# A change to a kernel

A Trainium2 kernel in raw Bass. Each change is traced through the code before it is run; then its result is given, and at the end why.

## The inputs

From the reference program:

~~~python
kernel_name = 'mk_macaron_d1_jaxref_r4_3b79d4'
_drawn_inputs = setup_inputs
def setup_inputs(seed: int=0):
    np.random.seed(seed)
    _w = jnp.asarray
    def _L0_attn_setup():
        import jax, jax.numpy as jnp
        import numpy as np
        from jax import lax
        B, T, HID, NH = (4, 512, 256, 16)
        D = HID // NH
        LN_EPS = 1e-05
        NORM_EPS = 1e-06
        key = jax.random.key(seed)
        ks = jax.random.split(key, 3)
        s = 0.02
        return {'x': jax.random.normal(ks[0], (B, T, HID), jnp.float32), 'ln_g': jnp.ones((HID,), jnp.float32), 'ln_b': jnp.zeros((HID,), jnp.float32), 'w_qkvb': jax.random.normal(ks[1], (HID, 4 * HID), jnp.float32) * s, 'b_qkvb': jnp.zeros((4 * HID,), jnp.float32), 'w_out': jax.random.normal(ks[2], (HID, HID), jnp.float32) * s, 'b_out': jnp.zeros((HID,), jnp.float32)}
    _L0_attn_in = _L0_attn_setup()
    def _L0_ffn_setup():
        import jax, jax.numpy as jnp
        import numpy as np
        D_IN, D_HID = (256, 1024)
        def _ternary(key, shape):
            return jax.random.randint(key, shape, -1, 2).astype(jnp.float32)
        def _tlin(x, w, s):
            return jnp.einsum('bsi,oi->bso', x, w) * s
        key = jax.random.key(seed)
        ks = jax.random.split(key, 12)
        inv = lambda fan: 1.0 / np.sqrt(fan).astype(np.float32)
        return {'x': jax.random.normal(ks[0], (4, 512, D_IN), dtype=jnp.float32), 'w1_w': _ternary(ks[1], (D_HID, D_IN)), 'w1_s': jax.random.uniform(ks[2], (D_HID,), dtype=jnp.float32) * inv(D_IN), 'w2_w': _ternary(ks[3], (D_HID, D_IN)), 'w2_s': jax.random.uniform(ks[4], (D_HID,), dtype=jnp.float32) * inv(D_IN), 'h1_w': _ternary(ks[5], (D_HID, D_HID)), 'h1_s': jax.random.uniform(ks[6], (D_HID,), dtype=jnp.float32) * inv(D_HID), 'h2_w': _ternary(ks[7], (D_HID, D_HID)), 'h2_s': jax.random.uniform(ks[8], (D_HID,), dtype=jnp.float32) * inv(D_HID), 'w3_w': _ternary(ks[9], (D_IN, D_HID)), 'w3_s': jax.random.uniform(ks[10], (D_IN,), dtype=jnp.float32) * inv(D_HID)}
    _L0_ffn_in = _L0_ffn_setup()
    _d = {'L0_attn_x': _L0_attn_in['x'], 'L0_attn_ln_g': _L0_attn_in['ln_g'], 'L0_attn_ln_b': _L0_attn_in['ln_b'], 'L0_attn_w_qkvb': _L0_attn_in['w_qkvb'], 'L0_attn_b_qkvb': _L0_attn_in['b_qkvb'], 'L0_attn_w_out': _L0_attn_in['w_out'], 'L0_attn_b_out': _L0_attn_in['b_out'], 'L0_ffn_w1_w': _L0_ffn_in['w1_w'], 'L0_ffn_w1_s': _L0_ffn_in['w1_s'], 'L0_ffn_w2_w': _L0_ffn_in['w2_w'], 'L0_ffn_w2_s': _L0_ffn_in['w2_s'], 'L0_ffn_h1_w': _L0_ffn_in['h1_w'], 'L0_ffn_h1_s': _L0_ffn_in['h1_s'], 'L0_ffn_h2_w': _L0_ffn_in['h2_w'], 'L0_ffn_h2_s': _L0_ffn_in['h2_s'], 'L0_ffn_w3_w': _L0_ffn_in['w3_w'], 'L0_ffn_w3_s': _L0_ffn_in['w3_s']}
    _x0 = _d['L0_attn_x']
    _d['L0_attn_x'] = jax.random.normal(jax.random.fold_in(jax.random.key(seed), 1), (4, 1024, 256), dtype=_x0.dtype)
    del _x0
    return _d
def setup_inputs(seed=0):
    import zlib
    import numpy as np
    out = dict(_drawn_inputs(seed))
    spreads = {'L0_attn_ln_g': (1.0, 0.2),
     'L0_attn_ln_b': (0.0, 0.1),
     'L0_attn_b_qkvb': (0.0, 0.1),
     'L0_attn_b_out': (0.0, 0.1)}
    factors = {}
    for name, (base, spread) in spreads.items():
        noise = np.random.default_rng([zlib.crc32(name.encode()), seed]).standard_normal(out[name].shape)
        drawn = base * np.exp(spread * noise) if base else spread * noise
        out[name] = jnp.asarray(drawn.astype(out[name].dtype))
    for name, factor in factors.items():
        out[name] = (out[name] * factor).astype(out[name].dtype)
    return out
~~~

## The kernel

This version passes the check below. Parts that the changes do not touch are left out, as marked.

~~~python
from contextlib import ExitStack
import concourse.bass as bass
from concourse import mybir
F32 = mybir.dt.float32
F16 = mybir.dt.float16
ALU = mybir.AluOpType
ACT = mybir.ActivationFunctionType
AX = mybir.AxisListType
P = 128
B, T, HID = 4, 1024, 256
NH, D = 16, 16
FF = 1024
LN_EPS = 1e-5
NORM_EPS = 1e-6
KT_IN = HID // P
KT_FF = FF // P
SLAB_T = 128
SLABS = T // SLAB_T
N = B * SLAB_T
C = 16
CH = SLAB_T // C
HP = P // D
QUADS = P // 32
GB = KT_IN * B
GP = GB // 2
ITEMS = GP * CH
RUNS = 2 * ITEMS
COLS = KT_IN * N
HALVES = 2
HCH = CH // HALVES
HRUNS = RUNS // HALVES
RING = 4
PAR = {}
# ... lines 34 to 36 left out
NPAR = sum(n for _, n in PAR.values())
W_AT = {}
for _name, _n in (("w1", KT_IN * FF), ("w2", KT_IN * FF), ("h1", KT_FF * FF), ("h2", KT_FF * FF), ("w3", KT_FF * HID)):
    W_AT[_name] = (sum(n for _, n in W_AT.values()), _n)
W_COLS = sum(n for _, n in W_AT.values())
W_PIECE = 2048
W_PIECES = W_COLS // W_PIECE
W_STAGES = 3
W_DONE = {name: -(-(at + n) // W_PIECE) for name, (at, n) in W_AT.items()}
KK = [(t, t) for t in range(1, C)]
QK = [(t, t + 1) for t in range(C)]
KK_AT = [HRUNS * t * (t - 1) // 2 for t in range(C + 1)]
DOTS = HALVES * (len(KK) + len(QK))
DOT_KK = [h * len(KK) for h in range(HALVES)]
DOT_QK = [HALVES * len(KK) + h * len(QK) for h in range(HALVES)]
PAIR_BUFFERS = 2
L1, L2, L3, LO = 0, 2 * KT_FF, 2 * KT_FF + 4 * KT_FF, 2 * KT_FF + 8 * KT_FF
SLOTS = LO + KT_FF
FFN_BANKS = 4
FFN_S, FFN_V = 4 * KT_FF, KT_IN
FFN_U = FFN_S + FFN_V
UNITS = 3 * KT_FF
ATT_BANKS = 2
PROJ = [2, 3, 0, 1, 6, 7, 4, 5]
ATT_USES = "SSSS" + "VV" + "SSSS" + "V" * DOTS + "VV"
U_PROJ = [0, 1, 2, 3, 6, 7, 8, 9]
U_NORM = 4
U_DOTS = 10
U_OUT = U_DOTS + DOTS
ATT_U = len(ATT_USES)
AV, AS = ATT_USES.count("V"), ATT_USES.count("S")
STEP_KNORM = 1
CHUNK_STEPS = 2 + 2 * (C - 1) + 1
ATT_STEPS = STEP_KNORM + CH * CHUNK_STEPS + 1
TICKS = 2 * SLOTS
E_PROJ = [20, 21, 22, 23, 26, 27, 28, 29]
E_NORM = 25
E_RETR = [36] + [54 + 12 * c for c in range(CH - 1)]
E_STATE = [E_RETR[0] + 16] + [e + 10 for e in E_RETR[1:]]
E_OUT = 165
LN_ATT = dict(sum=0, mean=3, square=5, sq_sum=6, var=9, root=11, apply=15, low=17)
LN_B = dict(sum=30, mean=33, square=36, sq_sum=37, var=40, root=52, apply=63, low=65)
LN_NEXT = dict(sum=101, mean=103, square=112, sq_sum=113, var=118, root=126, apply=138, low=140)
LN_LAST = dict(sum=20, mean=21, square=22, sq_sum=23, var=24, root=26, apply=30, low=30)
LN_SECOND = dict(sum=46, mean=48, square=50, sq_sum=51, var=54, root=60, apply=70, low=80)
BESIDE_B, BESIDE_NEXT = (None, 0, 1), (5, 6, 7)
BOTH, ONE_FIRST, ONE_LAST = (TICKS, 1, 1), (SLOTS, 24, 20), (SLOTS, 1, 31)
def ticks_of(slot, kind):
    slots, head_slots, head_ticks = kind
    def upto(x):
        if x <= head_slots:
            return x * head_ticks // head_slots
        return head_ticks + (x - head_slots) * (TICKS - head_ticks) // (slots - head_slots)
    return range(upto(slot), upto(slot + 1))
def is_zero(v):
    return isinstance(v, int) and v == 0
def reads(who, j):
    return ATT_USES[:j + 1].count(who)
def dots_beside(c):
    if 1 <= c < HCH:
        return range(DOT_KK[1] + 5 * (c - 1), DOT_KK[1] + 5 * c)
    if c >= HCH:
        return range(DOT_QK[0] + 4 * (c - HCH), DOT_QK[0] + 4 * (c - HCH) + 4)
    return range(0)
TAKE_STEPS = range(5, C, 2)
PAIR_LEAD = 4
DOT_TICK = {DOT_KK[0] + i: E_RETR[0] + 1 + i for i in range(len(KK))}
for _c in range(CH):
    DOT_TICK.update({q: E_RETR[_c] + 3 + 3 * i // 2 for i, q in enumerate(dots_beside(_c))})
DOT_TICK.update({DOT_QK[1] + i: E_STATE[-1] + 2 + i for i in range(len(QK))})
def dots_at(tick):
    return [q for q, e in DOT_TICK.items() if e == tick]
def dot(q):
    if q < DOT_QK[0]:
        h, j = divmod(q, len(KK))
        return (False, h) + KK[j]
    h, j = divmod(q - DOT_QK[0], len(QK))
    return (True, h) + QK[j]
def build(nc, x, w, wqkvb, wout, par, out):
    with ExitStack() as ctx:
        def sb(name, shape, dt=F32):
            return ctx.enter_context(nc.sbuf_tensor(name, shape, dt))
        def bank(name):
            return ctx.enter_context(nc.psum_tensor(name, [P, 512], F32))
        def sem(name):
            return ctx.enter_context(nc.semaphore(name))
# ... lines 123 to 128 left out
        average = sb("average", [P, P])
        head_ones = sb("head_ones", [P, P])
        quad_ones = sb("quad_ones", [P, QUADS])
        head_ones16 = sb("head_ones16", [P, P], F16)
        head_minus16 = sb("head_minus16", [P, P], F16)
        side_ones = sb("side_ones", [P, 2])
        X = sb("X", [P, RING, KT_IN, N])
        xc = sb("xc", [P, KT_IN, N])
# ... lines 137 to 145 left out
        KQ = sb("KQ", [P, 2, COLS])
        V = sb("V", [P, COLS])
        beta = sb("beta", [P, COLS])
        U = sb("U", [P, COLS])
        O = sb("O", [P, COLS])
# ... lines 151 to 153 left out
        NK = sb("NK", [P, HALVES, KK_AT[C]])
        stage = NK[:, :, :].rearrange("p h n -> p (h n)")
        pairs = sb("pairs", [P, PAIR_BUFFERS, N])
        pairs_hi = sb("pairs_hi", [P, PAIR_BUFFERS, N], F16)
        pairs_lo = sb("pairs_lo", [P, PAIR_BUFFERS, N], F16)
        qk_u = sb("qk_u", [P, 2, N])
        KTr = sb("KTr", [P, ITEMS, 32])
        Kz = sb("Kz", [P, GP, P])
# ... lines 162 to 175 left out
        masks_step, masks_ready, side_ready, consts_ready, state_zeroed, w_ready = (sem(n) for n in (
            "masks_step", "masks_ready", "side_ready", "consts_ready", "state_zeroed", "w_ready"))
# ... lines 178 to 181 left out
        hid_mixed, hid_hi_ready, hid_lo_ready = sem("hid_mixed"), sem("hid_hi_ready"), sem("hid_lo_ready")
        att_filled, att_read_v, att_read_s = sem("att_filled"), sem("att_read_v"), sem("att_read_s")
        att_offset, att_normed, k_rooted = sem("att_offset"), sem("att_normed"), sem("k_rooted")
        y_scaled, y_added, k_ready, k_turned, pairs_made, pairs_hi_ready, pairs_ready, kz_ready = (sem(n) for n in (
            "y_scaled", "y_added", "k_ready", "k_turned", "pairs_made", "pairs_hi_ready", "pairs_ready", "kz_ready"))
        retr_ready, resid_ready, q_saved, u_turned, u_ready, dstate_ready, state_ready = (sem(n) for n in (
            "retr_ready", "resid_ready", "q_saved", "u_turned", "u_ready", "dstate_ready", "state_ready"))
        att_step, o_ready = sem("att_step"), sem("o_ready")
        def p(name, j):
            a = PAR[name][0] + j
            return par_sb[:, a:a + 1]
# ... lines 193 to 201 left out
        def half(ap, h):
            return ap.rearrange("p (g h r t) -> p g h r t", h=HALVES, r=2 * HCH, t=C)[:, :, h, :, :]
        def at_chunk(ap, c):
            return ap.rearrange("p (g c b t) -> p g c b t", c=CH, b=2, t=C)[:, :, c, :, :]
        def packed(ap, n):
            return ap.rearrange("p (g r w) -> p g r w", g=GP, w=n)
        def nk_row(t, c):
            row = NK[:, c // HCH, KK_AT[t]:KK_AT[t + 1]]
            return row.rearrange("p (g c b t) -> p g c b t", c=HCH, b=2, t=t)[:, :, c % HCH, :, :]
        def four(ap):
            return ap.rearrange("p (g b) t -> p g b t", b=2)
        def ffn_ps(off, j):
            return ffn_bank[(off + j) % FFN_BANKS][:, :]
        def pair(buf, q):
            w = dot(q)[3]
            return buf[:, q % PAIR_BUFFERS, 0:HRUNS * w]
        block = ctx.enter_context(nc.Block())
        FIRST, SECOND = (0, 0, 0), (1, 2, 1)
# ... lines 220 to 222 left out
        def run(eng, alone, iteration):
            second = (1, 1, "ffn1", 1, 0)
            alone(FIRST, (0, 0, "ffn1", 0, 0), second)
            iteration(0, ONE_FIRST, SECOND, None, (2, 0, "att", None, 0), None, (3, 2, "ffn1", 2, 1))
            with eng.Fori(1, SLABS - 2) as s:
                a, b = calls_of(s)
                iteration(s, BOTH, a, b, (s * 3 + 1, s, "att", None, s),
                          (s * 3 + 2, s - 1, "ffn2", b[0], s + 1), (s * 3 + 3, s + 2, "ffn1", s * 2 + 2, s + 1))
            s = SLABS - 2
            a, b = calls_of(s)
            iteration(s, BOTH, a, b, (s * 3 + 1, s, "att", None, s), (s * 3 + 2, s - 1, "ffn2", b[0], s + 1),
                      (s * 3 + 3, s + 1, "att", None, s + 1))
            iteration(s + 1, ONE_LAST, None, LAST2, None, (s * 3 + 4, s, "ffn2", LAST2[0], s + 2), None)
            alone(LAST, (s * 3 + 5, s + 1, "ffn2", LAST[0], s + 2), None)
        def in_order(s, kind, a, b, jobs, attention, ln, ffn):
            calls = [c for c in (a, b) if c]
            for slot in range(kind[0]):
                for tick in ticks_of(slot, kind):
                    for job, at in zip(jobs, (LN_ATT, LN_B if a else LN_LAST, LN_NEXT)):
                        if job:
                            for part in [p for p, e in at.items() if e == tick]:
                                ln(part, job)
                    attention(s, tick)
                ffn(calls[slot // SLOTS], slot % SLOTS)
        def by_itself(call, job, second, ln, ffn):
            for part in LN_SECOND:
                ln(part, job)
            for k in range(SLOTS):
                if second:
                    for part in [p for p, e in LN_SECOND.items() if e == k]:
                        ln(part, second)
                ffn(call, k)
        @block.sync
        def _(sp):
            def load(s, slot):
                sp.dma_start(X[:, bass.ds(slot, 1), :, :], x[:, bass.ds(s, 1), :, :]).then_inc(x_loaded, 16)
            def store(s, slot):
                sp.dma_start(out[:, bass.ds(s, 1), :, :], X[:, bass.ds(slot, 1), :, :]).then_inc(stored, 16)
            def stage_piece(i):
                if i >= W_STAGES:
                    sp.wait_ge(w_ready, i - W_STAGES + 1)
                a = i % W_STAGES * W_PIECE
                sp.dma_start(stage[:, a:a + W_PIECE], w[:, i * W_PIECE:(i + 1) * W_PIECE]).then_inc(w_staged, 16)
                sp.wait_ge(w_staged, 16 * (i + 1))
            sp.dma_start(par_sb[:, :], par).then_inc(par_loaded, 16)
            load(0, 0)
            sp.wait_ge(x_loaded, 16)
            for i in range(W_PIECES):
                stage_piece(i)
                if i == 2:
                    load(1, 1)
            sp.dma_start(wqkvb_sb[:, :, :], wqkvb).then_inc(att_w_loaded, 16)
            sp.dma_start(wout_sb[:, :, :], wout).then_inc(att_w_loaded, 16)
            for s in range(2, RING):
                sp.wait_ge(x_loaded, 16 * s)
                load(s, s)
            with sp.Fori(0, SLABS - RING) as s:
                sp.wait_ge(ffn_added, (s * 2 + 4) * FFN_V)
                store(s, s % RING)
                sp.wait_ge(stored, (s + 1) * 16)
                sp.wait_ge(x_loaded, s * 16 + 16 * RING)
                load(s + RING, s % RING)
            for s in range(SLABS - RING, SLABS):
                sp.wait_ge(ffn_added, ((2 * s + 3 if s < SLABS - 2 else SLABS + s) + 1) * FFN_V)
                store(s, s % RING)
            sp.wait_ge(stored, 16 * SLABS)
        @block.gpsimd
        def _(pool):
            pool.memset(average[:, :], 1.0 / HID).then_inc(masks_ready, 1)
            pool.memset(head_ones[:, :], 1.0).then_inc(masks_step, 1)
            pool.wait_ge(masks_step, 1)
            view = head_ones[:, :].rearrange("p (h i) -> p h i", i=D)
# ... lines 295 to 298 left out
                               pattern=[[D, HP], [0, D]], channel_multiplier=-1).then_inc(masks_ready, 1)
            pool.memset(state[:, :, :], 0.0).then_inc(state_zeroed, 1)
            pool.memset(state_bd[:, :, :], 0.0).then_inc(state_ready, 1)
            pool.wait_ge(side_ready, 4)
            def ln(part, job):
                i, s, kind, n, _ = job
                if part == "sum":
                    if kind == "ffn1":
                        pool.wait_ge(x_loaded, s * 16 + 16)
                    elif kind == "ffn2":
                        pool.wait_ge(att_read_v, (s + 1) * AV)
                    else:
                        pool.wait_ge(ffn_added, FFN_V if is_zero(s) else (2 * SLABS - 3) * FFN_V if isinstance(s, int) and s == SLABS - 1
                                     else s * (2 * FFN_V) + 0)
                    if not is_zero(i):
                        pool.wait_ge(ln_read, i * 2)
                    pool.tensor_tensor(feature_sum[:, :].unsqueeze(1), slab(s)[:, 0:1, :], slab(s)[:, 1:2, :], ALU.add).then_inc(ln_summed, 1)
                if part == "sq_sum":
                    pool.wait_ge(ln_squared, i * 1 + 1)
                    sq = xn if kind == "att" else gate
                    pool.tensor_tensor(feature_sum[:, :], sq[:, 0, :], sq[:, 1, :], ALU.add).then_inc(ln_sq_summed, 1)
                if part == "low" and kind != "att":
                    pool.wait_ge(ln_hi, n * 1 + 1)
                    pool.tensor_tensor(xn_lo[:, :, :], xn[:, :, :], xn_hi[:, :, :], ALU.subtract).then_inc(ln_lo, 1)
                if part == "low" and kind == "att":
                    pool.wait_ge(ln_normed, i * 1 + 1)
                    pool.tensor_tensor(xc[:, :, :], xc[:, :, :], both(roots[:, 0, :]), ALU.mult).then_inc(y_scaled, 1)
                    pool.wait_ge(y_scaled, s * 1 + 1)
                    resid = slab(s + RING)
                    pool.tensor_tensor(resid, resid, xc[:, :, :], ALU.add).then_inc(y_added, 1)
# ... lines 329 to 333 left out
            def ffn(call, k):
                n, _, _ = call
                if k < L2 and k % 2:
                    m = k // 2
                    pool.wait_ge(ffn_read, n * FFN_S + (2 * m + 2))
                    pool.tensor_tensor(hid[:, m % 3, :], hid[:, m % 3, :], gate[:, m % 2, :], ALU.mult).then_inc(hid_mixed, 1)
                    if m >= 1:
                        low(n, m - 1)
                elif k == L2:
                    low(n, KT_FF - 1)
                elif L2 <= k < LO and k % 8 == 7:
                    u = KT_FF + (k - L2) // 8 * 2
                    low(n, u)
                    low(n, u + 1)
            def make_pairs(s, q):
                of_q, h, t, w = dot(q)
                if q == 0:
                    pool.wait_ge(k_ready, s * KT_IN + KT_IN)
                if q >= PAIR_BUFFERS:
                    pool.wait_ge(pairs_ready, s * DOTS + (q - PAIR_BUFFERS + 1))
                later = half(KQ[:, 1 if of_q else 0, :], h)[:, :, :, t:t + 1].to_broadcast([P, GP, 2 * HCH, w])
                pool.tensor_tensor(packed(pair(pairs, q), w), later, half(KQ[:, 0, :], h)[:, :, :, 0:w], ALU.mult).then_inc(pairs_made, 1)
            def low_pairs(s, q):
                pool.wait_ge(pairs_hi_ready, s * DOTS + (q + 1))
                if q >= PAIR_BUFFERS:
                    pool.wait_ge(att_filled, s * ATT_U + (U_DOTS + q - PAIR_BUFFERS + 1))
                pool.tensor_tensor(pair(pairs_lo, q), pair(pairs, q), pair(pairs_hi, q), ALU.subtract).then_inc(pairs_ready, 1)
            def make_kz(s, c):
                if c >= 1:
                    pool.wait_ge(dstate_ready, s * CH + c)
                keys = KTr[:, :, :].rearrange("p (g c) w -> p g c w", c=CH)[:, :, c:c + 1, :]
                pool.tensor_tensor(Kz[:, :, :].rearrange("p g (q w) -> p g q w", w=32),
                                   keys.to_broadcast([P, GP, QUADS, 32]),
                                   quad_ones[:, :].unsqueeze(1).unsqueeze(3).to_broadcast([P, GP, QUADS, 32]),
                                   ALU.mult).then_inc(kz_ready, 1)
            def attention(s, e):
                for q in dots_at(e + PAIR_LEAD):
                    make_pairs(s, q)
                for q in dots_at(e + PAIR_LEAD - 1):
                    low_pairs(s, q)
                for c in range(CH):
                    if e == E_RETR[c]:
                        if c == 0:
                            pool.wait_ge(k_turned, s * 1 + 1)
                        make_kz(s, c)
            def alone(call, job, second):
                by_itself(call, job, second, ln, ffn)
            def iteration(s, kind, a, b, *jobs):
                in_order(s, kind, a, b, jobs, attention, ln, ffn)
            run(pool, alone, iteration)
        @block.scalar
        def _(act):
# ... lines 386 to 389 left out
            act.wait_ge(consts_ready, 2)
            def ln(part, job):
                i, _, kind, _, _ = job
                if part == "square":
                    act.wait_ge(ln_read, i * 2 + 1)
                    sq = xn if kind == "att" else gate
                    act.activation(sq[:, :, :], xc[:, :, :], ACT.Square).then_inc(ln_squared, 1)
                if part == "root":
                    act.wait_ge(ln_inverted, i * 1 + 1)
                    r = roots[:, :, :] if kind == "att" else roots[:, 0, :]
                    act.activation(r, r, ACT.Sqrt).then_inc(ln_rooted, 1)
                if part == "apply":
                    act.wait_ge(ln_normed, i * 1 + 1)
                    if kind == "att":
                        for k in range(KT_IN):
                            act.activation(xn[:, k, :], xn[:, k, :], ACT.Identity, scale=ln_gain[:, k:k + 1],
                                           bias=p("ln_b", k)).then_inc(att_normed, 1)
                    else:
                        act.copy(xn_hi[:, :, :], xn[:, :, :]).then_inc(ln_hi, 1)
# ... lines 409 to 413 left out
            def ffn(call, k):
                n, off, _ = call
                if k < L2:
                    m = k // 2
                    act.wait_ge(ffn_filled, n * FFN_U + (k + 1))
                    if k % 2 == 0:
                        if m >= 2:
                            act.wait_ge(hid_mixed, n * KT_FF + (m - 1))
                        act.activation(gate[:, m % 2, :], ffn_ps(off, k), ACT.Silu, scale=p("w1_s", m)).then_inc(ffn_read, 1)
                    else:
                        if m >= 3:
                            act.wait_ge(hid_lo_ready, n * UNITS + (m - 2))
                        act.activation(hid[:, m % 3, :], ffn_ps(off, k), ACT.Copy, scale=p("w2_s", m)).then_inc(ffn_read, 1)
                        if m >= 1:
                            high(n, m - 1)
                elif k == L2:
                    high(n, KT_FF - 1)
                elif L2 <= k < LO and k % 8 == 7:
                    u = KT_FF + (k - L2) // 8 * 2
                    for i in range(2):
                        j = KT_FF + u + i
                        layer, m = divmod(u + i, KT_FF)
                        act.wait_ge(ffn_filled, n * FFN_U + (j + 1))
                        act.wait_ge(hid_lo_ready, n * UNITS + (u + i - 2))
                        act.activation(hid[:, (u + i) % 3, :], ffn_ps(off, j), ACT.Gelu,
                                       scale=p(("h1_s", "h2_s")[layer - 1], m)).then_inc(ffn_read, 1)
                    for i in range(2):
                        act.wait_ge(ffn_read, n * FFN_S + (KT_FF + u + i + 1))
                        high(n, u + i)
            def project(s, i):
                j, use = PROJ[i], U_PROJ[i]
                which, g = divmod(j, KT_IN)
                cols = slice(g * N, (g + 1) * N)
                ps = att_bank[use % ATT_BANKS][:, :]
                dest = (KQ[:, 1, cols], k_raw[:, cols], V[:, cols], beta[:, cols])[which]
                act.wait_ge(att_filled, s * ATT_U + (use + 1))
                if which == 1:
                    act.activation(k_sq[:, cols], ps, ACT.Square, bias=p("b_qkvb", j))
                act.activation(dest, ps, ACT.Sigmoid if which == 3 else ACT.Identity, bias=p("b_qkvb", j)).then_inc(att_read_s, 1)
            def high_pairs(s, q):
                act.wait_ge(pairs_made, s * DOTS + (q + 1))
                if q >= PAIR_BUFFERS:
                    act.wait_ge(att_filled, s * ATT_U + (U_DOTS + q - PAIR_BUFFERS + 1))
                act.copy(pair(pairs_hi, q), pair(pairs, q)).then_inc(pairs_hi_ready, 1)
            def attention(s, e):
                for q in dots_at(e + PAIR_LEAD):
                    high_pairs(s, q)
                for i in range(len(PROJ)):
                    if e == E_PROJ[i]:
                        project(s, i)
                if e == E_PROJ[-1] + 1:
                    act.wait_ge(att_step, s * ATT_STEPS + STEP_KNORM)
                    act.activation(k_sq[:, :], k_sq[:, :], ACT.Sqrt).then_inc(k_rooted, 1)
                for c in range(CH):
                    if e == E_RETR[c] + 2:
                        act.wait_ge(resid_ready, s * CH + (c + 1))
                        act.copy(at_chunk(O[:, :], c), four(retr_ps.rearrange("p (g w) -> p g w", w=2 * C)[:, :, C:2 * C])).then_inc(q_saved, 1)
            def alone(call, job, second):
                by_itself(call, job, second, ln, ffn)
            def iteration(s, kind, a, b, *jobs):
                in_order(s, kind, a, b, jobs, attention, ln, ffn)
            run(act, alone, iteration)
        @block.vector
        def _(dve):
            dve.wait_ge(masks_ready, 2)
            of_head = head_ones[:, :].rearrange("p (q b w) -> p q b w", b=2, w=D)[:, :, :, 0]
            nc.vector.tensor_reduce(quad_ones[:, :], of_head, AX.X, ALU.add).then_inc(side_ready, 1)
            nc.vector.tensor_reduce(side_ones[:, :], of_head.rearrange("p q b -> p b q"), AX.X, ALU.add).then_inc(side_ready, 1)
            nc.vector.tensor_copy(head_ones16[:, :], head_ones[:, :]).then_inc(side_ready, 1)
            nc.vector.tensor_scalar(head_minus16[:, :], head_ones[:, :], -1.0, None, ALU.mult).then_inc(side_ready, 1)
            dve.wait_ge(consts_ready, 2)
            dve.wait_ge(state_zeroed, 1)
            dve.wait_ge(side_ready, 4)
            def convert(i):
                a = i % W_STAGES * W_PIECE
                dve.wait_ge(w_staged, 16 * (i + 1))
                nc.vector.tensor_copy(w_sb[:, i * W_PIECE:(i + 1) * W_PIECE], stage[:, a:a + W_PIECE]).then_inc(w_ready, 1)
            def ln_center(job):
                i, s, _, _, ys = job
                if not is_zero(ys):
                    dve.wait_ge(y_added, ys * 1)
                dve.wait_ge(ln_filled, i * 2 + 1)
                nc.vector.tensor_tensor(xc[:, :, :], slab(s), both(ln_bank[:, :]), ALU.subtract).then_inc(ln_read, 1)
            def ln_invert(job):
                i, s, kind, _, _ = job
                dve.wait_ge(ln_filled, i * 2 + 2)
# ... lines 500 to 515 left out
            def ffn_out(call):
                n, off, s = call
                xs = slab(s)
                for m in range(KT_IN):
                    j = FFN_S + m
                    dve.wait_ge(ffn_filled, n * FFN_U + (j + 1))
                    nc.vector.scalar_tensor_tensor(xs[:, m, :], ffn_ps(off, j), w3_half[:, m:m + 1],
                                                   xs[:, m, :], ALU.mult, ALU.add).then_inc(ffn_added, 1)
# ... lines 524 to 539 left out
            def take_dots(s, q):
                of_q, h, t, w = dot(q)
                ps = packed(use(s, U_DOTS + q)[:, 0:HRUNS * w], w)
                if not of_q:
                    nc.vector.tensor_tensor(packed(NK[:, h, KK_AT[t]:KK_AT[t + 1]], w), ps,
                                            half(beta[:, :], h)[:, :, :, t:t + 1].to_broadcast([P, GP, 2 * HCH, w]),
                                            ALU.mult).then_inc(att_read_v, 1)
                    return
                buf = packed(qk_u[:, q % 2, 0:HRUNS * w], w)
                nc.vector.tensor_tensor(buf, ps, half(U[:, :], h)[:, :, :, 0:w], ALU.mult).then_inc(att_read_v, 1)
                dve.wait_ge(att_read_v, s * AV + reads("V", U_DOTS + q))
                done = nc.vector.tensor_reduce(half(O_in[:, :], h)[:, :, :, t], buf, AX.X, ALU.add)
                if q == DOTS - 1:
                    done.then_inc(att_step, 1)
            def chunk(s, c, beside):
                count = [STEP_KNORM + c * CHUNK_STEPS]
                def step(ins):
                    count[0] += 1
                    ins.then_inc(att_step, 1)
                def last_step():
                    dve.wait_ge(att_step, s * ATT_STEPS + count[0])
                if c == HCH:
                    dve.wait_ge(att_read_v, s * AV + reads("V", U_DOTS + DOT_KK[c // HCH] + len(KK) - 1))
                if c == 0:
                    dve.wait_ge(att_read_s, s * AS + AS)
                    dve.wait_ge(y_added, s * 1 + 1)
                dots = list(dots_beside(c))
                dve.wait_ge(retr_ready, s * CH + (c + 1))
                retr = retr_ps.rearrange("p (g w) -> p g w", w=2 * C)[:, :, 0:C]
                nc.vector.tensor_tensor(four(resid[:, :, :]), at_chunk(V[:, :], c), four(retr), ALU.subtract).then_inc(resid_ready, 1)
                dve.wait_ge(resid_ready, s * CH + (c + 1))
                heads = terms[:, :, :, 0].rearrange("p t g -> p g t")
                step(nc.vector.tensor_tensor(four(heads), four(resid[:, :, :]), at_chunk(beta[:, :], c), ALU.mult))
                u = at_chunk(U[:, :], c)
                last_step()
                step(nc.vector.tensor_copy(u[:, :, :, 0], four(terms[:, 0, :, 0:1])[:, :, :, 0]))
                for t in range(1, C):
                    if c == 0:
                        take_dots(s, DOT_KK[0] + t - 1)
                        dve.wait_ge(att_read_v, s * AV + reads("V", U_DOTS + DOT_KK[0] + t - 1))
                    last_step()
                    step(nc.vector.tensor_tensor(four(terms[:, t, :, 1:t + 1]), nk_row(t, c), u[:, :, :, 0:t], ALU.mult))
                    last_step()
                    step(nc.vector.tensor_reduce(u[:, :, :, t], four(terms[:, t, :, 0:t + 1]), AX.X, ALU.add))
                    if dots and t in TAKE_STEPS:
                        take_dots(s, dots.pop(0))
                last_step()
                nc.vector.transpose(UTr[:, :, :], u.rearrange("p g b t -> p g (b t)")).then_inc(u_turned, 1)
                dve.wait_ge(u_turned, s * CH + (c + 1))
                nc.vector.tensor_tensor(Uz[:, :, :, :], UTr[:, :, :].unsqueeze(2).to_broadcast([P, GP, 2, 32]),
                                        side_ones[:, :].unsqueeze(1).unsqueeze(3).to_broadcast([P, GP, 2, 32]),
                                        ALU.mult).then_inc(u_ready, 1)
                for q in dots:
                    take_dots(s, q)
                beside()
                dve.wait_ge(dstate_ready, s * CH + (c + 1))
                step(nc.vector.tensor_tensor(state[:, :, :], state[:, :, :], dstate_ps.rearrange("p (g w) -> p g w", w=32), ALU.add))
                last_step()
                nc.vector.tensor_tensor(state_bd[:, :, :].rearrange("p g (q w) -> p g q w", w=32),
                                        state[:, :, :].unsqueeze(2).to_broadcast([P, GB, QUADS, 32]),
                                        head_ones[:, :].rearrange("p (q w) -> p q w", w=32).unsqueeze(1).to_broadcast([P, GB, QUADS, 32]),
                                        ALU.mult).then_inc(state_ready, 1)
# ... lines 602 to 612 left out
            def alone(call, job, second):
                ln_center(job)
                ln_invert(job)
                ln_norm(job)
                if second:
                    for i in range(W_PIECES):
                        convert(i)
                    ln_center(second)
                    ln_invert(second)
                    ln_norm(second)
                ffn_out(call)
            def iteration(s, kind, a, b, att_job, b_job, next_job):
                if att_job:
                    ln_center(att_job)
                    ln_invert(att_job)
                    ln_norm(att_job)
                if not a:
                    ln_center(b_job)
                    ln_invert(b_job)
                key_invert(s)
                if not a:
                    ln_norm(b_job)
                key_scale(s)
                if a and b:
                    ln_center(b_job)
                dve.wait_ge(att_read_s, s * AS + 6)
                for c in range(CH):
                    def beside():
                        for job, chunks in ((b_job if a else None, BESIDE_B), (next_job, BESIDE_NEXT)):
                            if job and c in chunks:
                                (ln_center, ln_invert, ln_norm)[chunks.index(c)](job)
                        if c == HCH - 1 and a and b:
                            ffn_out(a)
                    chunk(s, c, beside)
                att_out(s)
                ffn_out(b or a)
            run(dve, alone, iteration)
        @block.tensor
        def _(pe):
            def ln(part, job):
                i = job[0]
                if part == "mean":
                    pe.wait_ge(ln_summed, i * 1 + 1)
                    if not is_zero(i):
                        pe.wait_ge(ln_read, i * 2)
                if part == "var":
                    pe.wait_ge(ln_sq_summed, i * 1 + 1)
                if part in ("mean", "var"):
                    nc.tensor.matmul(ln_bank[:, :], average[:, :], feature_sum[:, :], start=True, stop=True).then_inc(ln_filled, 1)
# ... lines 662 to 671 left out
            def ffn(call, k, starting=False):
                n, off, _ = call
                def loaded(name):
                    if starting:
                        pe.wait_ge(w_ready, W_DONE[name])
                if k < L2:
                    m, up = divmod(k, 2)
                    if k == 0:
                        loaded("w2")
                        pe.wait_ge(ln_lo, n * 1 + 1)
                    bank_free(call, k)
                    name = "w2" if up else "w1"
                    for kk in range(KT_IN):
                        for part, v in enumerate((xn_hi, xn_lo)):
                            mm = nc.tensor.matmul(ffn_ps(off, k), weight(name, kk, m), v[:, kk, :],
                                                  start=kk == 0 and part == 0, stop=kk == KT_IN - 1 and part == 1)
                    mm.then_inc(ffn_filled, 1)
                    return
                layer, name = (0, "h1") if k < L3 else (1, "h2") if k < LO else (2, "w3")
                pair, kk = divmod(k - (L2, L3, LO)[layer], KT_FF)
                if kk == 0:
                    if pair == 0:
                        loaded(name)
                    for i in range(2):
                        bank_free(call, 2 * KT_FF + layer * KT_FF + 2 * pair + i)
                if pair == 0:
                    pe.wait_ge(hid_lo_ready, n * UNITS + (layer * KT_FF + kk + 1))
                for i in range(2):
                    j = 2 * KT_FF + layer * KT_FF + 2 * pair + i
                    for part, v in enumerate((hid_hi[layer % 2], hid_lo[layer % 2])):
                        mm = nc.tensor.matmul(ffn_ps(off, j), weight(name, kk, 2 * pair + i), v[:, kk, :],
                                              start=kk == 0 and part == 0, stop=kk == KT_FF - 1 and part == 1)
                    if kk == KT_FF - 1:
                        mm.then_inc(ffn_filled, 1)
            def att_use(s, j):
                i = j - ATT_BANKS
                if i >= 0:
                    if ATT_USES[i] == "V":
                        pe.wait_ge(att_read_v, s * AV + reads("V", i))
                    else:
                        pe.wait_ge(att_read_s, s * AS + reads("S", i))
                elif not is_zero(s):
                    pe.wait_ge(att_read_v, s * AV + (i + 1))
                return att_bank[j % ATT_BANKS]
            def project(s, i):
                ps, j = att_use(s, U_PROJ[i]), PROJ[i]
                for k in range(KT_IN):
                    mm = nc.tensor.matmul(ps[:, :], wqkvb_sb[:, k, j * P:(j + 1) * P], xn[:, k, :], start=k == 0, stop=k == KT_IN - 1)
                mm.then_inc(att_filled, 1)
            def dots(s, q):
                pe.wait_ge(pairs_ready, s * DOTS + (q + 1))
                ps, w = att_use(s, U_DOTS + q), HRUNS * dot(q)[3]
                ones = head_ones16 if dot(q)[0] else head_minus16
                nc.tensor.matmul(ps[:, 0:w], ones[:, :], pair(pairs_hi, q), start=True, stop=False)
                nc.tensor.matmul(ps[:, 0:w], ones[:, :], pair(pairs_lo, q), start=False, stop=True).then_inc(att_filled, 1)
            def retrieve(s, c):
                if c == 0:
                    pe.wait_ge(k_ready, s * KT_IN + KT_IN)
                pe.wait_ge(state_ready, s * CH + (c + 1))
                for g in range(GB):
                    cols = KQ[:, :, :].rearrange("p w (i n) -> p w i n", n=32)[:, :, (g // 2) * CH + c, (g % 2) * C:(g % 2 + 1) * C]
                    mm = nc.tensor.matmul(retr_ps[:, g * 2 * C:(g + 1) * 2 * C], state_bd[:, g, :], cols, start=True, stop=True)
                mm.then_inc(retr_ready, 1)
            def update(s, c):
                pe.wait_ge(kz_ready, s * CH + (c + 1))
                pe.wait_ge(u_ready, s * CH + (c + 1))
                pe.wait_ge(q_saved, s * CH + (c + 1))
                for g in range(GP):
                    mm = nc.tensor.matmul(dstate_ps[:, g * 64:(g + 1) * 64], Kz[:, g, :], Uz[:, g, :, :].rearrange("p b w -> p (b w)"), start=True, stop=True)
                mm.then_inc(dstate_ready, 1)
# ... lines 742 to 748 left out
            def attention(s, e):
                for i in range(len(PROJ)):
                    if e == E_PROJ[i]:
                        if i == 0:
                            pe.wait_ge(att_normed, s * KT_IN + KT_IN)
                        project(s, i)
                if e == E_NORM:
                    pe.wait_ge(att_read_s, s * AS + KT_IN)
                    for g in range(KT_IN):
                        ps = att_use(s, U_NORM + g)
                        nc.tensor.matmul(ps[:, :], head_ones[:, :], k_sq[:, g * N:(g + 1) * N], start=True, stop=True).then_inc(att_filled, 1)
                for c in range(CH):
                    if e == E_RETR[c]:
                        retrieve(s, c)
                    if e == E_STATE[c]:
                        update(s, c)
                for q in dots_at(e):
                    dots(s, q)
                if e == E_OUT:
                    att_out(s)
            def alone(call, job, second):
                by_itself(call, job, second, ln, lambda c, k: ffn(c, k, second is not None))
            def iteration(s, kind, a, b, *jobs):
                if is_zero(s):
                    pe.wait_ge(att_w_loaded, 32)
                in_order(s, kind, a, b, jobs, attention, ln, ffn)
            pe.wait_ge(masks_ready, 2)
            pe.wait_ge(side_ready, 4)
            run(pe, alone, iteration)
def kernel(**inputs):
    import numpy as np
# ... lines 780 to 797 left out
    args = [nc.dram_tensor(f"in_{n}", list(a.shape), F32, kind="ExternalInput").ap() for n, a in arrays.items()]
    out = nc.dram_tensor("out", list(x.shape), F32, kind="ExternalOutput").ap()
# ... lines 800 to 804 left out
~~~

## The check

Each version is built for the chip and then run in the instruction-level simulator with its race detector on. The run must end, and the outputs must be finite and agree with the reference within bounds. A version can fail by a data race, a semaphore race, a deadlock, NaN or inf, wrong values, a read of memory that it has not written, or a refusal by the build. The simulator fills memory that was never written with NaN and refuses most reads of bytes that still belong to an earlier tile.

## Change 1, to the kernel above

~~~diff
--- before.py
+++ after.py
@@ -49,7 +49,7 @@
 DOTS = HALVES * (len(KK) + len(QK))
 DOT_KK = [h * len(KK) for h in range(HALVES)]
 DOT_QK = [HALVES * len(KK) + h * len(QK) for h in range(HALVES)]
-PAIR_BUFFERS = 2
+PAIR_BUFFERS = 4
 L1, L2, L3, LO = 0, 2 * KT_FF, 2 * KT_FF + 4 * KT_FF, 2 * KT_FF + 8 * KT_FF
 SLOTS = LO + KT_FF
 FFN_BANKS = 4
@@ -69,18 +69,19 @@
 CHUNK_STEPS = 2 + 2 * (C - 1) + 1
 ATT_STEPS = STEP_KNORM + CH * CHUNK_STEPS + 1
 TICKS = 2 * SLOTS
+ACT_LAG, POOL_LAG = 1, 2
 E_PROJ = [20, 21, 22, 23, 26, 27, 28, 29]
 E_NORM = 25
-E_RETR = [36] + [54 + 12 * c for c in range(CH - 1)]
-E_STATE = [E_RETR[0] + 16] + [e + 10 for e in E_RETR[1:]]
-E_OUT = 165
+E_RETR = [36] + [59 + 12 * c for c in range(CH - 1)]
+E_STATE = [E_RETR[0] + 20] + [e + 10 for e in E_RETR[1:]]
+E_OUT = 163
 LN_ATT = dict(sum=0, mean=3, square=5, sq_sum=6, var=9, root=11, apply=15, low=17)
-LN_B = dict(sum=30, mean=33, square=36, sq_sum=37, var=40, root=52, apply=63, low=65)
-LN_NEXT = dict(sum=101, mean=103, square=112, sq_sum=113, var=118, root=126, apply=138, low=140)
-LN_LAST = dict(sum=20, mean=21, square=22, sq_sum=23, var=24, root=26, apply=30, low=30)
+LN_B = dict(sum=30, mean=33, square=36, sq_sum=37, var=40, root=58, apply=69, low=71)
+LN_NEXT = dict(sum=106, mean=108, square=117, sq_sum=118, var=123, root=130, apply=143, low=145)
+LN_LAST = dict(sum=20, mean=21, square=22, sq_sum=23, var=24, root=26, apply=31, low=31)
 LN_SECOND = dict(sum=46, mean=48, square=50, sq_sum=51, var=54, root=60, apply=70, low=80)
 BESIDE_B, BESIDE_NEXT = (None, 0, 1), (5, 6, 7)
-BOTH, ONE_FIRST, ONE_LAST = (TICKS, 1, 1), (SLOTS, 24, 20), (SLOTS, 1, 31)
+BOTH, ONE_FIRST, ONE_LAST = (TICKS, 1, 1), (SLOTS, 24, 20), (SLOTS, 1, 32)
 def ticks_of(slot, kind):
     slots, head_slots, head_ticks = kind
     def upto(x):
@@ -98,9 +99,10 @@
     if c >= HCH:
         return range(DOT_QK[0] + 4 * (c - HCH), DOT_QK[0] + 4 * (c - HCH) + 4)
     return range(0)
+OUT_STEP = 12
 TAKE_STEPS = range(5, C, 2)
 PAIR_LEAD = 4
-DOT_TICK = {DOT_KK[0] + i: E_RETR[0] + 1 + i for i in range(len(KK))}
+DOT_TICK = {DOT_KK[0] + i: E_RETR[0] + 4 + i for i in range(len(KK))}
 for _c in range(CH):
     DOT_TICK.update({q: E_RETR[_c] + 3 + 3 * i // 2 for i, q in enumerate(dots_beside(_c))})
 DOT_TICK.update({DOT_QK[1] + i: E_STATE[-1] + 2 + i for i in range(len(QK))})
@@ -129,8 +131,7 @@
         average = sb("average", [P, P])
         head_ones = sb("head_ones", [P, P])
         quad_ones = sb("quad_ones", [P, QUADS])
-        head_ones16 = sb("head_ones16", [P, P], F16)
-        head_minus16 = sb("head_minus16", [P, P], F16)
+        head_minus = sb("head_minus", [P, P])
         side_ones = sb("side_ones", [P, 2])
         X = sb("X", [P, RING, KT_IN, N])
         xc = sb("xc", [P, KT_IN, N])
@@ -154,8 +155,6 @@
         NK = sb("NK", [P, HALVES, KK_AT[C]])
         stage = NK[:, :, :].rearrange("p h n -> p (h n)")
         pairs = sb("pairs", [P, PAIR_BUFFERS, N])
-        pairs_hi = sb("pairs_hi", [P, PAIR_BUFFERS, N], F16)
-        pairs_lo = sb("pairs_lo", [P, PAIR_BUFFERS, N], F16)
         qk_u = sb("qk_u", [P, 2, N])
         KTr = sb("KTr", [P, ITEMS, 32])
         Kz = sb("Kz", [P, GP, P])
@@ -182,8 +181,8 @@
         hid_mixed, hid_hi_ready, hid_lo_ready = sem("hid_mixed"), sem("hid_hi_ready"), sem("hid_lo_ready")
         att_filled, att_read_v, att_read_s = sem("att_filled"), sem("att_read_v"), sem("att_read_s")
         att_offset, att_normed, k_rooted = sem("att_offset"), sem("att_normed"), sem("k_rooted")
-        y_scaled, y_added, k_ready, k_turned, pairs_made, pairs_hi_ready, pairs_ready, kz_ready = (sem(n) for n in (
-            "y_scaled", "y_added", "k_ready", "k_turned", "pairs_made", "pairs_hi_ready", "pairs_ready", "kz_ready"))
+        y_scaled, y_added, k_ready, k_turned, pairs_ready, kz_ready = (sem(n) for n in (
+            "y_scaled", "y_added", "k_ready", "k_turned", "pairs_ready", "kz_ready"))
         retr_ready, resid_ready, q_saved, u_turned, u_ready, dstate_ready, state_ready = (sem(n) for n in (
             "retr_ready", "resid_ready", "q_saved", "u_turned", "u_ready", "dstate_ready", "state_ready"))
         att_step, o_ready = sem("att_step"), sem("o_ready")
@@ -234,7 +233,7 @@
                       (s * 3 + 3, s + 1, "att", None, s + 1))
             iteration(s + 1, ONE_LAST, None, LAST2, None, (s * 3 + 4, s, "ffn2", LAST2[0], s + 2), None)
             alone(LAST, (s * 3 + 5, s + 1, "ffn2", LAST[0], s + 2), None)
-        def in_order(s, kind, a, b, jobs, attention, ln, ffn):
+        def in_order(s, kind, a, b, jobs, attention, ln, ffn, lag=0):
             calls = [c for c in (a, b) if c]
             for slot in range(kind[0]):
                 for tick in ticks_of(slot, kind):
@@ -243,15 +242,18 @@
                             for part in [p for p, e in at.items() if e == tick]:
                                 ln(part, job)
                     attention(s, tick)
-                ffn(calls[slot // SLOTS], slot % SLOTS)
-        def by_itself(call, job, second, ln, ffn):
+                k = slot - lag
+                if k >= 0:
+                    ffn(calls[k // SLOTS], k % SLOTS)
+        def by_itself(call, job, second, ln, ffn, lag=0):
             for part in LN_SECOND:
                 ln(part, job)
             for k in range(SLOTS):
                 if second:
                     for part in [p for p, e in LN_SECOND.items() if e == k]:
                         ln(part, second)
-                ffn(call, k)
+                if k >= lag:
+                    ffn(call, k - lag)
         @block.sync
         def _(sp):
             def load(s, slot):
@@ -299,7 +301,7 @@
                                pattern=[[D, HP], [0, D]], channel_multiplier=-1).then_inc(masks_ready, 1)
             pool.memset(state[:, :, :], 0.0).then_inc(state_zeroed, 1)
             pool.memset(state_bd[:, :, :], 0.0).then_inc(state_ready, 1)
-            pool.wait_ge(side_ready, 4)
+            pool.wait_ge(side_ready, 3)
             def ln(part, job):
                 i, s, kind, n, _ = job
                 if part == "sum":
@@ -350,14 +352,9 @@
                 if q == 0:
                     pool.wait_ge(k_ready, s * KT_IN + KT_IN)
                 if q >= PAIR_BUFFERS:
-                    pool.wait_ge(pairs_ready, s * DOTS + (q - PAIR_BUFFERS + 1))
+                    pool.wait_ge(att_filled, s * ATT_U + (U_DOTS + q - PAIR_BUFFERS + 1))
                 later = half(KQ[:, 1 if of_q else 0, :], h)[:, :, :, t:t + 1].to_broadcast([P, GP, 2 * HCH, w])
-                pool.tensor_tensor(packed(pair(pairs, q), w), later, half(KQ[:, 0, :], h)[:, :, :, 0:w], ALU.mult).then_inc(pairs_made, 1)
-            def low_pairs(s, q):
-                pool.wait_ge(pairs_hi_ready, s * DOTS + (q + 1))
-                if q >= PAIR_BUFFERS:
-                    pool.wait_ge(att_filled, s * ATT_U + (U_DOTS + q - PAIR_BUFFERS + 1))
-                pool.tensor_tensor(pair(pairs_lo, q), pair(pairs, q), pair(pairs_hi, q), ALU.subtract).then_inc(pairs_ready, 1)
+                pool.tensor_tensor(packed(pair(pairs, q), w), later, half(KQ[:, 0, :], h)[:, :, :, 0:w], ALU.mult).then_inc(pairs_ready, 1)
             def make_kz(s, c):
                 if c >= 1:
                     pool.wait_ge(dstate_ready, s * CH + c)
@@ -369,17 +366,15 @@
             def attention(s, e):
                 for q in dots_at(e + PAIR_LEAD):
                     make_pairs(s, q)
-                for q in dots_at(e + PAIR_LEAD - 1):
-                    low_pairs(s, q)
                 for c in range(CH):
-                    if e == E_RETR[c]:
+                    if e == E_RETR[c] + 3:
                         if c == 0:
                             pool.wait_ge(k_turned, s * 1 + 1)
                         make_kz(s, c)
             def alone(call, job, second):
-                by_itself(call, job, second, ln, ffn)
+                by_itself(call, job, second, ln, ffn, POOL_LAG)
             def iteration(s, kind, a, b, *jobs):
-                in_order(s, kind, a, b, jobs, attention, ln, ffn)
+                in_order(s, kind, a, b, jobs, attention, ln, ffn, POOL_LAG)
             run(pool, alone, iteration)
         @block.scalar
         def _(act):
@@ -450,28 +445,21 @@
                 if which == 1:
                     act.activation(k_sq[:, cols], ps, ACT.Square, bias=p("b_qkvb", j))
                 act.activation(dest, ps, ACT.Sigmoid if which == 3 else ACT.Identity, bias=p("b_qkvb", j)).then_inc(att_read_s, 1)
-            def high_pairs(s, q):
-                act.wait_ge(pairs_made, s * DOTS + (q + 1))
-                if q >= PAIR_BUFFERS:
-                    act.wait_ge(att_filled, s * ATT_U + (U_DOTS + q - PAIR_BUFFERS + 1))
-                act.copy(pair(pairs_hi, q), pair(pairs, q)).then_inc(pairs_hi_ready, 1)
             def attention(s, e):
-                for q in dots_at(e + PAIR_LEAD):
-                    high_pairs(s, q)
                 for i in range(len(PROJ)):
-                    if e == E_PROJ[i]:
+                    if e == E_PROJ[i] + 1:
                         project(s, i)
-                if e == E_PROJ[-1] + 1:
+                if e == E_NORM + 6:
                     act.wait_ge(att_step, s * ATT_STEPS + STEP_KNORM)
                     act.activation(k_sq[:, :], k_sq[:, :], ACT.Sqrt).then_inc(k_rooted, 1)
                 for c in range(CH):
-                    if e == E_RETR[c] + 2:
+                    if e == E_RETR[c] + 5:
                         act.wait_ge(resid_ready, s * CH + (c + 1))
                         act.copy(at_chunk(O[:, :], c), four(retr_ps.rearrange("p (g w) -> p g w", w=2 * C)[:, :, C:2 * C])).then_inc(q_saved, 1)
             def alone(call, job, second):
-                by_itself(call, job, second, ln, ffn)
+                by_itself(call, job, second, ln, ffn, ACT_LAG)
             def iteration(s, kind, a, b, *jobs):
-                in_order(s, kind, a, b, jobs, attention, ln, ffn)
+                in_order(s, kind, a, b, jobs, attention, ln, ffn, ACT_LAG)
             run(act, alone, iteration)
         @block.vector
         def _(dve):
@@ -479,11 +467,10 @@
             of_head = head_ones[:, :].rearrange("p (q b w) -> p q b w", b=2, w=D)[:, :, :, 0]
             nc.vector.tensor_reduce(quad_ones[:, :], of_head, AX.X, ALU.add).then_inc(side_ready, 1)
             nc.vector.tensor_reduce(side_ones[:, :], of_head.rearrange("p q b -> p b q"), AX.X, ALU.add).then_inc(side_ready, 1)
-            nc.vector.tensor_copy(head_ones16[:, :], head_ones[:, :]).then_inc(side_ready, 1)
-            nc.vector.tensor_scalar(head_minus16[:, :], head_ones[:, :], -1.0, None, ALU.mult).then_inc(side_ready, 1)
+            nc.vector.tensor_scalar(head_minus[:, :], head_ones[:, :], -1.0, None, ALU.mult).then_inc(side_ready, 1)
             dve.wait_ge(consts_ready, 2)
             dve.wait_ge(state_zeroed, 1)
-            dve.wait_ge(side_ready, 4)
+            dve.wait_ge(side_ready, 3)
             def convert(i):
                 a = i % W_STAGES * W_PIECE
                 dve.wait_ge(w_staged, 16 * (i + 1))
@@ -551,7 +538,7 @@
                 done = nc.vector.tensor_reduce(half(O_in[:, :], h)[:, :, :, t], buf, AX.X, ALU.add)
                 if q == DOTS - 1:
                     done.then_inc(att_step, 1)
-            def chunk(s, c, beside):
+            def chunk(s, c, beside, call):
                 count = [STEP_KNORM + c * CHUNK_STEPS]
                 def step(ins):
                     count[0] += 1
@@ -581,6 +568,8 @@
                     step(nc.vector.tensor_tensor(four(terms[:, t, :, 1:t + 1]), nk_row(t, c), u[:, :, :, 0:t], ALU.mult))
                     last_step()
                     step(nc.vector.tensor_reduce(u[:, :, :, t], four(terms[:, t, :, 0:t + 1]), AX.X, ALU.add))
+                    if call and t == OUT_STEP:
+                        ffn_out(call)
                     if dots and t in TAKE_STEPS:
                         take_dots(s, dots.pop(0))
                 last_step()
@@ -641,9 +630,7 @@
                         for job, chunks in ((b_job if a else None, BESIDE_B), (next_job, BESIDE_NEXT)):
                             if job and c in chunks:
                                 (ln_center, ln_invert, ln_norm)[chunks.index(c)](job)
-                        if c == HCH - 1 and a and b:
-                            ffn_out(a)
-                    chunk(s, c, beside)
+                    chunk(s, c, beside, a if c == HCH - 1 and b else None)
                 att_out(s)
                 ffn_out(b or a)
             run(dve, alone, iteration)
@@ -721,9 +708,8 @@
             def dots(s, q):
                 pe.wait_ge(pairs_ready, s * DOTS + (q + 1))
                 ps, w = att_use(s, U_DOTS + q), HRUNS * dot(q)[3]
-                ones = head_ones16 if dot(q)[0] else head_minus16
-                nc.tensor.matmul(ps[:, 0:w], ones[:, :], pair(pairs_hi, q), start=True, stop=False)
-                nc.tensor.matmul(ps[:, 0:w], ones[:, :], pair(pairs_lo, q), start=False, stop=True).then_inc(att_filled, 1)
+                ones = head_ones if dot(q)[0] else head_minus
+                nc.tensor.matmul(ps[:, 0:w], ones[:, :], pair(pairs, q), start=True, stop=True).then_inc(att_filled, 1)
             def retrieve(s, c):
                 if c == 0:
                     pe.wait_ge(k_ready, s * KT_IN + KT_IN)
@@ -773,7 +759,7 @@
                     pe.wait_ge(att_w_loaded, 32)
                 in_order(s, kind, a, b, jobs, attention, ln, ffn)
             pe.wait_ge(masks_ready, 2)
-            pe.wait_ge(side_ready, 4)
+            pe.wait_ge(side_ready, 3)
             run(pe, alone, iteration)
 def kernel(**inputs):
     import numpy as np
~~~

### Trace

1. Hunks in order.
- `PAIR_BUFFERS` goes 2→4.
- New `ACT_LAG, POOL_LAG = 1, 2`; the E_* and LN_* tick tables shift; ONE_LAST packs 32 ticks into slot 0; new `OUT_STEP`; the first dots start at `E_RETR[0] + 4`.
- `head_ones16`/`head_minus16` become fp32 `head_minus`; `pairs_hi`, `pairs_lo` and the semaphores `pairs_made`, `pairs_hi_ready` go.
- `in_order`/`by_itself` gain `lag`.
- `side_ready` waits drop 4→3 (pool, dve, pe).
- Pool: `make_pairs` waits on `att_filled` and increments `pairs_ready`; `make_kz` moves to +3.
- ACT: `high_pairs` goes; `project` moves to +1, Sqrt to tick 31, the O copy to +5.
- DVE: `ffn_out(a)` moves from `beside` to t == 12 of chunk 3.
- PE: one fp32 matmul per dot.

2. Space and operands. KT_IN=2, so GB=8, GP=4, ITEMS=32, RUNS=64, HRUNS=32, N=512. `pairs` grows by 2·512·4 = 4096 bytes per partition. The two fp16 buffers freed 2·(2·512·2) = 4096. The two fp16 masks (512 bytes) become one 512-byte `head_minus`. Net zero. The matmul is fp32 by fp32 with 32·w ≤ 512 columns, which is the one-bank limit the Trainium skill gives for a matmul output. The old pair of matmuls summed a high and a low part; `start=True, stop=True` on the whole fp32 value gives the same sum.

3. Is `head_minus` written before use? DVE writes it after `masks_ready` 2, with `then_inc(side_ready, 1)`. There are now three increments, and PE does `wait_ge(side_ready, 3)` before `run`. All three must have landed, so the mask is complete. The printed lines hold no surviving reader of the removed names.

4. Can `make_pairs` overwrite a buffer that PE still reads? Uses q and q−4 share a buffer. At q=4 pool waits `att_filled >= s*ATT_U + U_DOTS + 1`, PE's increment on the matmul of q=0. At q=61 it waits on q=57. For q<4 in the next slab, q==0 waits `k_ready`, which DVE raises after the previous slab's dots were taken (`att_out` and `key_scale` are partly left out, but `DOT_QK[1]` can only be taken there, ahead of the next iteration). Pool's q=1..3 follow that wait. Both WAR and WAW are covered.

5. Are dots issued in q order, as the counts require? q 0..14 run at ticks 40..54. Chunk 1 gives 15..19 at 62,63,65,66,68; chunk 2 starts at 74; chunk 3 has 86,87,89,90,92. Chunk 4 begins QK 30 at 98, and chunk 7 has 134..138. QK 46..61 run at 143..158. The ticks are monotone with no duplicates, and E_OUT=163 follows 158, below 176.

6. Does the lag drop ffn work? SLOTS=88, TICKS=176. Pool with lag 2 ends a two-call iteration at k=173, which is k=85 of b; ACT ends at 86. Their last action in `ffn` is at `LO`−1 = 79, since `L2 <= k < LO` bounds the last branch. Slots 80..87 are empty for both. `by_itself` drops the same empty slots. The index `calls[k // SLOTS]` switches to b at k=88, so no work goes to the wrong call.

7. Do lagged ffn waits form a cycle with PE? PE slot 22 (`kk`=6) needs unit 6, pool k=15 at slot 17; slot 23 needs unit 7, pool k=16 at slot 18. PE slot 54 needs units 14,15 (k=47): ACT slot 48, pool slot 49. Slot 86 needs k=79: pool slot 81. Pool blocks at tick e on `att_filled` for q−4, at most PE tick e in the dense run (e=49 makes q=13 and waits for q=9, PE tick 49). PE reaches tick 49 needing unit 8, pool slot 25, and, through ACT's reads at slot 40, unit 10, pool slot 33. ACT k=16 at slot 17 needs `hid_mixed` 8, assuming `high` waits it (left out): pool k=15, also slot 17, which itself needs ACT k=15 at slot 16. No loop.

8. The squeezed kinds. In ONE_FIRST, pool slot 49 has walked ticks up to 82 while PE at slot 54 has walked up to 94, so pool's attention waits are already met. In ONE_LAST, slot 0 holds ticks 0..31, and pool slot 18 reaches tick 60, needing dot q=12 (tick 52), which PE issues near slot 13, before its slot 23. The ACT order at tick 31 is LN_LAST apply, then Sqrt. Apply needs `ln_norm(b_job)`, which precedes `key_scale`; Sqrt needs `att_step` from the key step before it. The last projection is at 30. If `key_invert` itself needed the root there would be a loop, but its body is partly left out; the two ticks were both 30 before and have the same relative order.

9. The moved `ffn_out(a)`. In chunk 3 (retrieve at tick 83), DVE at t=12 waits for `ffn_filled` of uses 32 and 33, completed in PE slot 87. By t=11 DVE has taken four dots, the last at PE tick 90. Can PE stop before 90 waiting on `ffn_out(a)`? FFN_U=34, so assuming b's offset is 2 (`calls_of` is left out), j=0,1 reuse banks of a's uses 30,31, read by ACT at slot 80. Only j=2, slot 90, needs a's use 32. In slot 90 `attention(s, tick)` issues the dot first and only then `ffn`. So DVE gets its t=11 dot and runs `ffn_out`, and PE moves on. The fifth dot (tick 92) is taken at t=13, after that release. With the old place after all dots, PE slot 90 would have waited on DVE and DVE on tick 92; the move avoids this. `ffn_out` increments `ffn_added`, not `att_step`, so `last_step` counts hold. With no b, or with a None, the argument is None and the final `ffn_out(b or a)` covers the call.

10. Layer-norm ticks. ACT root at 58 needs `ln_invert` in chunk 0's `beside`, after dot 54 and before `dstate_ready`. Apply at 69 needs chunk 1's `beside`, after dot 68. For the next job: center in chunk 5 (mean 108, square 117), invert in chunk 6 (its last dot at 126, root 130), norm in chunk 7 (last dot 138, apply 143). PE needs nothing from ACT beyond those ticks to reach the dots named.

11. Projection and state. PE norm at 25 needs ACT reads at up to tick 24 (`E_PROJ[3] + 1`); ACT reaches it needing only PE tick 23. `make_kz` at +3 comes after `dstate_ready` of the chunk before and ahead of `E_STATE` at +10 (or +20 for chunk 0); the O copy at +5 raises `q_saved` before that update as well. Chunk 0's update at 56 follows dot 54.

12. Buffers under the lag. The Square into `gate` falls at ticks 36 and 117, well after pool's last gate read (slots 17 and 105), and the `gate`, `hid` and bank waits keep their counts.

Weighing: nothing found fails first. The riskiest new place is chunk 3, closed by `if call and t == OUT_STEP:` sitting between the dots of ticks 90 and 92; the riskiest access is the pair buffer reuse, closed by the `att_filled` wait. The forecast is a pass, with remaining doubt on partly hidden `bank_free`, `key_invert` and `key_scale`.

Verdict before the run: it passes the check (chance of passing: 86 in 100).

### Result

The version passed the check.

## Why change 1 passed

A near version deadlocked:

~~~text
DeadlockException: Deadlock detected!
simulate(): machine quiescent with 12 timeline(s) still parked — deadlock:
  Core 0: PL waits for an instruction of its own.
  The program has branches, so an instruction said to be still to come may never run.
  Core 0: PL is stuck at I-276 (TensorTensor, kernel.py:360): pairs_ready (Sem139) is 0 and must be >= 1. PL I-280 (TensorTensor, kernel.py:365) would add 1, but comes 2 instructions after this wait, on the same engine; 247 more instructions would add to it.
[cut]
~~~

From that version to this one (the hunks that bear on the fault; 9 others are left out):

~~~diff
--- before.py
+++ after.py
@@ -50,5 +50,5 @@
 DOT_KK = [h * len(KK) for h in range(HALVES)]
 DOT_QK = [HALVES * len(KK) + h * len(QK) for h in range(HALVES)]
-PAIR_BUFFERS = 2
+PAIR_BUFFERS = 4
 L1, L2, L3, LO = 0, 2 * KT_FF, 2 * KT_FF + 4 * KT_FF, 2 * KT_FF + 8 * KT_FF
 SLOTS = LO + KT_FF
@@ -102,5 +102,5 @@
 OUT_STEP = 12
 TAKE_STEPS = range(5, C, 2)
-PAIR_LEAD, HIGH_LEAD, LOW_LEAD = 6, 4, 3
+PAIR_LEAD = 4
 DOT_TICK = {DOT_KK[0] + i: E_RETR[0] + 4 + i for i in range(len(KK))}
 for _c in range(CH):
@@ -356,12 +353,7 @@
                     pool.wait_ge(k_ready, s * KT_IN + KT_IN)
                 if q >= PAIR_BUFFERS:
-                    pool.wait_ge(pairs_ready, s * DOTS + (q - PAIR_BUFFERS + 1))
+                    pool.wait_ge(att_filled, s * ATT_U + (U_DOTS + q - PAIR_BUFFERS + 1))
                 later = half(KQ[:, 1 if of_q else 0, :], h)[:, :, :, t:t + 1].to_broadcast([P, GP, 2 * HCH, w])
-                pool.tensor_tensor(packed(pair(pairs, q), w), later, half(KQ[:, 0, :], h)[:, :, :, 0:w], ALU.mult).then_inc(pairs_made, 1)
-            def low_pairs(s, q):
-                pool.wait_ge(pairs_hi_ready, s * DOTS + (q + 1))
-                if q >= PAIR_BUFFERS:
-                    pool.wait_ge(att_filled, s * ATT_U + (U_DOTS + q - PAIR_BUFFERS + 1))
-                pool.tensor_tensor(pair(pairs_lo, q), pair(pairs, q), pair(pairs_hi, q), ALU.subtract).then_inc(pairs_ready, 1)
+                pool.tensor_tensor(packed(pair(pairs, q), w), later, half(KQ[:, 0, :], h)[:, :, :, 0:w], ALU.mult).then_inc(pairs_ready, 1)
             def make_kz(s, c):
                 if c >= 1:
@@ -375,6 +367,4 @@
                 for q in dots_at(e + PAIR_LEAD):
                     make_pairs(s, q)
-                for q in dots_at(e + LOW_LEAD):
-                    low_pairs(s, q)
                 for c in range(CH):
                     if e == E_RETR[c] + 3:
~~~

Pool's buffer-reuse wait is the weak place: it must wait on something that does not stand later in Pool's own stream. Now `make_pairs` waits `att_filled, s * ATT_U + (U_DOTS + q - PAIR_BUFFERS + 1)`, which PE's matmul of q-4 raises. With `PAIR_LEAD = 4`, q=4 is made at tick 40 and waits for dot 0 at PE tick 40, whose pair Pool made at tick 36.

The near version had two buffers, `PAIR_LEAD, HIGH_LEAD, LOW_LEAD = 6, 4, 3` and a wait on `pairs_ready`, which Pool's own `low_pairs` raises. Its q=2 is made at tick 36 and needs `pairs_ready` 1, but `low_pairs(0)` runs at tick 37, after q=3. That matches the message: PL at I-276 needs 1, and I-280 comes 2 instructions later on the same engine. In the old passing kernel lead 4 against 3 put `low_pairs(0)` before the making of q=2.

The rule, from the code and the message: an in-order engine that waits for an increment it issues only later never proceeds. The new version removes `low_pairs` and makes PE the releaser, after work Pool has already issued.

On a chip. No chip run of this version is shown, and a pass in the simulator leaves that open.

The trace in hindsight. The forecast was right. Steps 4 and 7 decided it: PE's `att_filled` guards reuse, and Pool at tick 49 needs only PE tick 49, both recounted.

Step 7's "PE slot 54 needs units 14,15" is off: slot 54 waits for count 15, units 0 to 14; unit 15 is needed at slot 55. Both units come from k=47, so the conclusion stands. Step 2's "gives the same sum" holds only up to rounding: the old low part was itself rounded to `F16` in `pairs_lo`.

Step 12's "falls at ticks 36 and 117" omits `LN_LAST` square 22 and `LN_SECOND` square 50. It also closes on slot positions; ACT's earlier `hid_lo_ready` waits order the square at tick 36.

Steps 4, 7, 8 and 9 rest partly on left-out `key_scale`, `key_invert`, `high`, `low`, `bank_free` or `calls_of`. The pass settles those doubts for the simulator. Step 9's claim about the old `ffn_out` place is not run.

To carry over. When a lead or a buffer count changes in a hand-ordered stream, find which engine raises each reuse wait, and if it is the waiting engine, check that the increment is issued before the wait.
